# A change to a kernel

A Trainium2 kernel in raw Bass. Each change is traced through the code before it is run; then its result is given, and at the end why.

## The inputs

From the reference program:

~~~python
kernel_name = 'mk_xattn_ffn_d2_seqx_r4_4503e3'
~~~

The reference program's inputs, by name, type and shape:

~~~text
x: float32 [2, 512, 512]
ctx_2048: float32 [2, 1024, 512]
L0_ffn_gate_w: float32 [8, 512]
L0_ffn_w1: float32 [8, 512, 1024]
L0_ffn_w2: float32 [8, 1024, 512]
L0_ffn_w3: float32 [8, 512, 1024]
L1_xattn_Wq: float32 [512, 512]
L1_xattn_bq: float32 [512]
L1_xattn_Wkv: float32 [512, 1024]
L1_xattn_bkv: float32 [1024]
L1_xattn_Wp: float32 [512, 512]
L1_xattn_bp: float32 [512]
L1_ffn_w_gate: float32 [2048, 512]
L1_ffn_w_up: float32 [2048, 512]
L1_ffn_w_down: float32 [512, 2048]
L1_ffn_ln_weight: float32 [2048]
~~~

## The kernel

This version passes the check below. Parts that the changes do not touch are left out, as marked.

~~~python
from contextlib import ExitStack
import concourse.bass as bass
from concourse import mybir
F32 = mybir.dt.float32
BF16 = mybir.dt.bfloat16
F16 = mybir.dt.float16
I16 = mybir.dt.int16
I32 = mybir.dt.int32
U8 = mybir.dt.uint8
ALU = mybir.AluOpType
ACT = mybir.ActivationFunctionType
X = mybir.AxisListType.X
BYTES = {F32: 4, I32: 4, BF16: 2, F16: 2, I16: 2, U8: 1}
P = 128
B, SQ, SK, D = 2, 512, 1024, 512
H, HD = 16, 32
T = B * SQ
NT = T // P
NC = B * SK // P
KC = D // P
# ... lines 21 to 25 left out
UNITS = B * H
QT, KT = SQ // P, SK // P
HALF = KT - QT
WID = [SQ if k < HALF else SQ - P * (k - HALF) for k in range(KT)]
OFF = [sum(WID[:k]) for k in range(KT)]
NP = sum(WID)
KBLK, QBLK = 4, 5
# ... lines 33 to 38 stand in the diff
SCALE = float(HD) ** -0.5
LN_EPS, RMS_EPS = 1e-5, 1e-6
CONSTS = 13
V_STEPS = 5
LN_STEPS = 3 * NT + 6
R_ASSIGNED, R_STEPS = 17, 36
F_STEPS_Q = 7 + 2 * NT
# ... lines 46 to 59 stand in the diff
        pe.wait_ge(ready, base + t + 1)
        if t >= 2:
            pe.wait_ge(copied, t - 1)
        for c in range(KC):
            ins = pe.transpose(banks[t % 2][:, c * P:(c + 1) * P], rows[:, t, c * P:(c + 1) * P], ident)
        ins.then_inc(turned, 1)
def program(nc, x, ctx_in, gate_w, w1, w2, w3, Wq, bq, Wkv, bkv, Wp, bp, w_gate, w_up, w_down, ln_w, out, stop=99):
    with ExitStack() as stack:
        def sem(name):
            return stack.enter_context(nc.semaphore(name))
        ARENA = 207 * 1024
        arena = stack.enter_context(nc.sbuf_tensor("arena", [P, ARENA], U8))
        scores = stack.enter_context(nc.psum_tensor("scores", [P, 4 * 512], F32))
        bank4 = stack.enter_context(nc.psum_tensor("bank4", [P, 512], F32))
        bank5 = stack.enter_context(nc.psum_tensor("bank5", [P, 512], F32))
        bank6 = stack.enter_context(nc.psum_tensor("bank6", [P, 512], F32))
        bank7 = stack.enter_context(nc.psum_tensor("bank7", [P, 512], F32))
        class Region:
            def __init__(self, start, end=ARENA):
                self.at, self.end = start, end
            def take(self, dtype, *shape):
                n = BYTES[dtype]
                for s in shape:
                    n *= s
                view = arena[:, self.at:self.at + n].bitcast(dtype)
                self.at += (n + 31) // 32 * 32
                assert self.at <= self.end, "the region is full"
                names = "abcdef"[:len(shape)]
                if len(shape) > 1:
                    sizes = {names[i]: shape[i] for i in range(len(shape))}
                    view = view.rearrange(f"p ({' '.join(names)}) -> p {' '.join(names)}", **sizes)
                return view
# ... lines 92 to 100 left out
        idb = keep.take(BF16, P)
# ... lines 102 to 115 left out
        wkv_loaded = sem("wkv_loaded")
        ctx_loaded = [sem(f"ctx_loaded{a}") for a in range(2)]
        ctx_turned, ctxT_ready = sem("ctx_turned"), sem("ctxT_ready")
        c1_done, cr_done, c2_done, c3_done = (sem(n) for n in ("c1_done", "cr_done", "c2_done", "c3_done"))
        k_proj, v_proj, kf_done, vf_done = (sem(n) for n in ("k_proj", "v_proj", "kf_done", "vf_done"))
# ... lines 121 to 123 left out
        k_turned, kT_ready = sem("k_turned"), sem("kT_ready")
        kst_stored = [sem(f"kst_stored{a}") for a in range(2)]
        ones_set = sem("ones_set")
        v_step, vmax_ready = sem("v_step"), sem("vmax_ready")
        rk = Region(base)
        kvrow = rk.take(BF16, B, H, KT, KROW)
        after_kvrow = rk.at
        wkv = rk.take(F32, KC, 2 * D)
        bkv_row = rk.take(F32, 2 * D)
        cin = [rk.take(F32, D) for _ in range(2)]
        cT = [rk.take(F32, KC, P) for _ in range(2)]
        cr = rk.take(F32, D)
        kf, kx, kr, kd, kqr = (rk.take(F32, H, HD) for _ in range(5))
        kam, ks, kinv = (rk.take(F32, H) for _ in range(3))
        krow = [rk.take(BF16, H, 3, HD) for _ in range(2)]
        kTbuf = [rk.take(BF16, H, P) for _ in range(2)]
        vf = rk.take(F32, NC, D)
        vam = kf.rearrange("p a b -> p (a b)")
# ... lines 142 to 151 stand in the diff
        eP = ra.take(F32, NP)
        p1 = ra.take(F16, NP)
        p2 = ra.take(F16, NP)
        mx = ra.take(F32, QT)
        mr = ra.take(F32, QT)
        mparts = ra.take(BF16, QT, 4)
        osum = ra.take(F32, QT, HD)
        rl = ra.take(F32, QT)
        rm = Region(base)
        wbuf = [(rm.take(F32, 2, KC, EH), rm.take(F32, EC, D)) for _ in range(2)]
        xsin = [rm.take(F32, D) for _ in range(2)]
# ... lines 163 to 228 left out
        def context_parts(u):
            rows = kvrow.rearrange("p b h t c -> p b h (t c)")
            view = rows[:, bass.ds(u // KT, 1), :, bass.ds((u % KT) * KROW, KBLK * HD)]
            return view.rearrange("p b h (c d) -> p (b h) c d", d=HD)
        def by_head(row):
            return row.rearrange("p (h d) -> p h d", h=H)
        def each(col, shape):
            return col.rearrange("p (n o) -> p n o", o=1).broadcast_to([P] + shape)
        x_t = x.rearrange("b (t p) d -> p (b t) d", p=P)
        out_t = out.rearrange("b (t p) d -> p (b t) d", p=P)
# ... lines 239 to 247 stand in the diff
        att_added = sem("att_added")
        gw_loaded, xs_zeroed = sem("gw_loaded"), sem("xs_zeroed")
        zero_made = sem("zero_made")
# ... lines 251 to 261 left out
        y_stored = [sem(f"y_stored{a}") for a in range(2)]
# ... lines 263 to 267 left out
        qst_stored = [sem(f"qst_stored{a}") for a in range(2)]
# ... lines 269 to 282 left out
        f_var, f_std = sem("f_var"), sem("f_std")
        stored = sem("stored")
# ... lines 285 to 294 stand in the diff
                sp.dma_start(cin[a], ctx_t[bass.ds(u, 1)].rearrange("a p d -> p (a d)")).then_inc(ctx_loaded[a], 16)
# ... lines 296 to 301 stand in the diff
                    sp.dma_start(out_t[:, t, :], xres[:, t, :]).then_inc(stored, 16)
                sp.wait_ge(stored, 16 * NT)
# ... lines 304 to 309 left out
            with sp.register("expert") as expert:
                def load_slot(u, a, k, first, last):
                    sp.reg_load(expert, slot_e[0:1, bass.ds(u, 1)])
# ... lines 313 to 322 stand in the diff
                    sp.dma_start(wbuf[a][1], w2[bass.ds(e, 1)].rearrange("e (k p) n -> p (e k) n", p=P)).then_inc(w_loaded[a], 16)
                sweep(sp, SLOTS, load_slot)
# ... lines 325 to 332 left out
            sp.dma_start(bq_row, bq.partition_broadcast(P)).then_inc(wq_loaded, 16)
            sp.dma_start(wp_sb, Wp.rearrange("(k p) n -> p k n", p=P)).then_inc(wp_loaded, 16)
            sp.dma_start(bp_row, bp.partition_broadcast(P)).then_inc(wp_loaded, 16)
            for a in range(2):
# ... lines 337 to 343 stand in the diff
            sweep(sp, H, load_head)
            if stop < 5:
# ... lines 346 to 351 left out
            sp.dma_start(lnw, ln_w.partition_broadcast(P)).then_inc(lnw_loaded, 16)
# ... lines 353 to 363 left out
        def _(pool):
# ... lines 365 to 384 left out
            pool.memset(kvrow[:, :, :, :, KBLK * HD:KROW].rearrange("p b h t c -> p (b h t) c"), 1.0).then_inc(ones_set, 1)
            def store_k(u, a, k, first, last):
                pool.wait_ge(kT_ready, 2 * u + 2)
                pool.dma_start(kst_d[:, :, bass.ds(u * P, P)].rearrange("h r n -> r h n"), kTbuf[a][0:K3]).then_inc(kst_stored[a], 16)
            sweep(pool, NC, store_k)
            pool.wait_ge(v_step, 1)
            pool.partition_all_reduce(svrow, vam, P, bass.bass_isa.ReduceOp.absmax).then_inc(vmax_ready, 1)
            pool.wait_ge(v_step, V_STEPS)
# ... lines 393 to 399 stand in the diff
            pool.memset(zero, 0.0).then_inc(zero_made, 1)
            pool.wait_ge(r_step, R_STEPS)
            pool.wait_ge(xs_zeroed, 16 * SLOTS)
            for t in range(NT):
                for j in range(2):
                    pool.indirect_dma_start(xs_d, bass.IndirectOffsetOnAxis(ap=posi[:, j, t:t + 1], axis=0), xn[:, t, :], None).then_inc(scattered, 16)
            def store_y(u, a, k, first, last):
                pool.wait_ge(y_ready, at(u))
                pool.dma_start(ys_d[bass.ds(u * P, P), :], yb[a]).then_inc(y_stored[a], 16)
            sweep(pool, SLOTS, store_y)
            for a, m in ((0, (SLOTS + 1) // 2), (1, SLOTS // 2)):
                pool.wait_ge(y_stored[a], 16 * m)
            for t in range(NT):
                for j in range(2):
                    pool.indirect_dma_start(grow[2 * t + j], None, ys_d, bass.IndirectOffsetOnAxis(ap=posi[:, j, t:t + 1], axis=0)).then_inc(gathered[t], 16)
            if stop < 3:
                return
            def store_q(u, a, k, first, last):
                pool.wait_ge(qT_ready, 2 * u + 2)
                pool.dma_start(qst_d[:, :, bass.ds(u * P, P)].rearrange("h r n -> r h n"), qTbuf[a][0:K3]).then_inc(qst_stored[a], 16)
            sweep(pool, NT, store_q)
# ... lines 421 to 427 stand in the diff
            if stop < 5:
                return
            for w in range(3):
                pool.wait_ge(fw_sum, w + 1)
                pool.partition_all_reduce(wst[:, 3 + w:4 + w], wst[:, w:w + 1], P, bass.bass_isa.ReduceOp.add).then_inc(fw_all, 1)
        @block.tensor
        def _(pe):
# ... lines 435 to 456 stand in the diff
                else:
                    pe.wait_ge(kf_done, at(u - 1))
                for c in range(KC):
                    ins = pe.matmul(scores[:, 0:D], cT[a][:, c], wkv[:, c, 0:D], start=c == 0, stop=c == KC - 1)
                ins.then_inc(k_proj, 1)
                if not first:
                    pe.wait_ge(vf_done, at(u - 1))
# ... lines 464 to 511 stand in the diff
                    pe.wait_ge(m_ready, at(u))
                if not (first and k < 2):
                    pe.wait_ge(exp_done, KT * u + k - 1)
                else:
                    pe.wait_ge(kT_ready, 2 * NC)
# ... lines 517 to 563 stand in the diff
                smax(0, 0, t)
            turn_m(0, 0)
            sweep(pe, UNITS, att_unit)
# ... lines 567 to 569 left out
            pe.wait_ge(m_ready, UNITS)
            pe.wait_ge(exp_done, UNITS * KT)
            pe.wait_ge(rl_done, UNITS)
            for c in range(KC):
                ins = pe.transpose(bank6[:, c * E:(c + 1) * E], gw[0:E, c * P:(c + 1) * P], idf[0:E, 0:E])
# ... lines 575 to 631 left out
            def turn_q(u, a, first):
# ... lines 633 to 635 left out
                for g, bank in enumerate((bank4, bank5)):
                    view = bank[:].bitcast(BF16)
# ... lines 638 to 660 left out
            def a1_turn(h, a, t, first):
                i = t % 2
                pe.wait_ge(p_ready, 8 * h + t + 1)
                for g, (bank, copied) in enumerate(((bank4, pT_lo), (bank5, pT_hi))):
# ... lines 665 to 668 left out
                    view = bank[:].bitcast(BF16)
                    for c in range(8):
                        ins = pe.transpose(view[:, c * P:(c + 1) * P], p16[i][:, (8 * g + c) * P:(8 * g + c + 1) * P].bitcast(BF16), idb)
                    ins.then_inc(p_turned, 1)
            def a1_pv(h, a, t, first):
                i = t % 2
                bank = (bank6, bank7)[a]
                pe.wait_ge(pT_lo, 8 * h + t + 1)
# ... lines 677 to 683 stand in the diff
                ins.then_inc(av_done, 1)
            def a1_head(h, a, k, first, last):
                for t in range(NT):
                    if t < NT - 2:
                        a1_scores(h, a, t + 2, False)
                    elif not last:
# ... lines 690 to 705 left out
            for t in range(NT):
# ... lines 707 to 712 left out
                bank = (bank4, bank5)[t % 2]
# ... lines 714 to 717 left out
            for t in range(NT):
                pe.wait_ge(oT_ready, at(t))
                bank = (bank6, bank7)[t % 2]
# ... lines 721 to 728 left out
            for w in range(3):
                pe.wait_ge(fw_int, 2 * w + 2)
                rows = wint if w < 2 else wint.rearrange("p (o c) n -> p o (c n)", o=KC)
                for o in range(FC if w < 2 else KC):
                    cols = KC if w < 2 else FC
                    for c0 in range(0, cols, 8 if w == 2 else 4):
                        bank = (bank4, bank5)[g % 2]
# ... lines 736 to 739 left out
                        view = bank[:].bitcast(BF16)
# ... lines 741 to 744 left out
            for t in range(NT):
                pe.wait_ge(f_step, F_STEPS_Q)
                bank = (bank6, bank7)[t % 2]
# ... lines 748 to 751 left out
                view = bank[:].bitcast(BF16)
# ... lines 753 to 768 left out
            for t in range(NT):
                pe.wait_ge(f2_step, 2 * t + 2)
                for g, bank in enumerate((bank4, bank5)):
                    if t:
                        pe.wait_ge(fhT_ready, 2 * (t - 1) + g + 1)
                    view = bank[:].bitcast(BF16)
                    for c in range(8):
                        ins = pe.transpose(view[:, c * P:(c + 1) * P], hqr[:, (8 * g + c) * P:(8 * g + c + 1) * P], idb)
                    ins.then_inc(fh_turned, 1)
                pe.wait_ge(fhT_ready, 2 * t + 2)
                bank = (bank6, bank7)[t % 2]
                if t >= 2:
                    pe.wait_ge(fout_done, t - 1)
                for c in range(FC):
                    ins = pe.matmul(bank[:, :], hqT[:, c], wdT[:, c], start=c == 0, stop=c == FC - 1)
# ... lines 784 to 792 stand in the diff
                parts = context_parts(u)
                act.activation(parts[:, :, 0:3:2], cin[a].rearrange("p (h o d) -> p h o d", h=H, o=1).broadcast_to([P, H, 2, HD]),
# ... lines 795 to 810 stand in the diff
                                   bank[:].bitcast(BF16)[0:K3, :], ACT.Copy).then_inc(kT_ready, 1)
            act.preload_act_table(ACT.Copy)
            sweep(act, NC, kv_tile)
# ... lines 814 to 816 left out
            std(1)
            for b in range(B):
# ... lines 819 to 834 stand in the diff
                    for j in (2 * g, 2 * g + 1):
                        if j == 2 * g and not first:
# ... lines 837 to 856 stand in the diff
                return
            def copy_rows(dst, turned, ready, banks):
                for t in range(NT):
                    act.wait_ge(turned, at(t))
                    act.activation(dst[:, :, t * P:(t + 1) * P], banks[t % 2][:].rearrange("p (c n) -> p c n", c=KC), ACT.Copy).then_inc(ready, 1)
# ... lines 862 to 865 left out
            def slot(u, a, k, first, last):
                for half in range(2):
                    if not first:
                        act.wait_ge(h_done, 2 * (u - 1) + half + 1)
                    act.wait_ge(up_done, 2 * u + half + 1)
# ... lines 871 to 877 stand in the diff
            sweep(act, SLOTS, slot)
            if stop < 3:
                return
# ... lines 881 to 887 stand in the diff
                                   bank[:].bitcast(BF16)[0:K3, :], ACT.Copy).then_inc(qT_ready, 1)
            def exp_tile(h, a, t, first):
# ... lines 890 to 896 stand in the diff
            def a1_head(h, a, k, first, last):
                for t in range(NT):
                    if t < NT - 1:
                        exp_tile(h, a, t + 1, first)
                    elif not last:
                        exp_tile(h + 1, 1 - a, 0, False)
                    act.wait_ge(p_turned, 2 * (8 * h + t) + 2)
                    act.activation(pT[t % 2][:, 8:16].rearrange("p c n -> p (c n)"), bank5[:].bitcast(I16), ACT.Copy).then_inc(pT_hi, 1)
# ... lines 905 to 911 left out
            for w in range(3):
                for o in range(FC if w < 2 else KC):
                    for c0 in range(1 if w < 2 else 2):
                        act.wait_ge(fw_turned, at(g))
                        bank = (bank4, bank5)[g % 2][:].bitcast(BF16)
# ... lines 917 to 939 left out
            for t in range(NT):
                for g, bank in enumerate((bank4, bank5)):
                    act.wait_ge(fh_turned, 2 * t + g + 1)
                    act.activation(hqT[:, 8 * g:8 * g + 8].rearrange("p c n -> p (c n)"), bank[:].bitcast(BF16), ACT.Copy).then_inc(fhT_ready, 1)
        @block.vector
        def _(dve):
            def kv_tile(u, a, k, first, last):
                parts = context_parts(u)
                dve.wait_ge(c1_done, at(u))
                if not first:
                    dve.wait_ge(c3_done, at(u - 1))
                dve.tensor_tensor(by_head(cr), by_head(cin[a]), parts[:, :, 0], ALU.subtract).then_inc(cr_done, 1)
                dve.wait_ge(k_proj, at(u))
# ... lines 953 to 960 stand in the diff
                dve.tensor_scalar(ks, kam, 1.0 / 127.0, 1e-8, ALU.mult, ALU.max).then_inc(ks_done, 1)
                dve.wait_ge(ks_done, at(u))
                dve.reciprocal(kinv, ks).then_inc(kinv_done, 1)
                dve.wait_ge(kinv_done, at(u))
                dve.tensor_tensor(kx, kf, each(kinv, [H, HD]), ALU.mult).then_inc(kx_done, 1)
                dve.wait_ge(kx_done, at(u))
# ... lines 967 to 972 stand in the diff
                dve.wait_ge(kd_done, at(u))
                dve.tensor_tensor(kqr, kd, krow[a][:, :, 0], ALU.subtract).then_inc(kqr_done, 1)
                dve.wait_ge(kq2_done, at(u))
                dve.wait_ge(kqr_done, at(u))
                dve.tensor_tensor(krow[a][:, :, 2], kqr, krow[a][:, :, 1], ALU.subtract).then_inc(krow_ready, 1)
            sweep(dve, NC, kv_tile)
            dve.wait_ge(vf_done, NC)
            dve.tensor_reduce(vam, vf.rearrange("p t d -> p d t"), X, ALU.max, apply_absolute_value=True).then_inc(v_step, 1)
# ... lines 981 to 986 left out
            dve.tensor_tensor(vf, vf, vinv.rearrange("p (o d) -> p o d", o=1).broadcast_to([P, NC, D]), ALU.mult).then_inc(v_step, 1)
            dve.wait_ge(v_step, 4)
            dve.tensor_scalar(vint, vf, MAGIC, MAGIC, ALU.add, ALU.subtract).then_inc(v_step, 1)
# ... lines 990 to 1000 left out
            def layer_norm(j, dst):
# ... lines 1002 to 1015 left out
                for t in range(NT):
                    dve.tensor_scalar(dst[:, t], xres[:, t], ln_t[:, 1, t:t + 1], ln_t[:, 5, t:t + 1], ALU.mult, ALU.add).then_inc(ln_step, 1)
# ... lines 1018 to 1020 left out
            for a in range(2):
                dve.wait_ge(kst_stored[a], 16 * (NC // 2))
            dve.wait_ge(v_step, V_STEPS)
            dve.wait_ge(krow_ready, NC)
            layer_norm(0, xn0)
            for b in range(B):
                s = slice(b * QT, (b + 1) * QT)
                rows = xn0[:, s].rearrange("p t (h d) -> p t h d", h=H)
                rest = qr[:, s].rearrange("p t (h d) -> p t h d", h=H)
# ... lines 1030 to 1051 stand in the diff
                dve.reduce_max(mx[:, t:t + 1], scores[:, s:s + 512 + (t + 1) * P], X).then_inc(max_done, 1)
            def split_m(u, first):
                dve.wait_ge(max_done, QT * u + QT)
                if not first:
                    dve.wait_ge(m_turned, at(u - 1))
                dve.tensor_scalar(mparts[:, :, 0], mx, -1.0, None, ALU.mult).then_inc(m_step, 1)
                dve.wait_ge(m_step, 4 * u + 1)
                dve.scalar_tensor_tensor(mr, mx, -1.0, mparts[:, :, 0], ALU.mult, ALU.subtract).then_inc(m_step, 1)
                dve.wait_ge(m_step, 4 * u + 2)
                dve.tensor_copy(mparts[:, :, 1], mr).then_inc(m_step, 1)
                dve.wait_ge(m_step, 4 * u + 3)
                dve.tensor_tensor(mparts[:, :, 2], mr, mparts[:, :, 1], ALU.subtract).then_inc(m_step, 1)
            def rest_of_p(u, g):
                s, e = OFF[2 * g], OFF[2 * g + 1] + WID[2 * g + 1]
                dve.wait_ge(p1_done, 4 * u + g + 1)
                dve.tensor_tensor(p2[:, s:e], eP[:, s:e], p1[:, s:e], ALU.subtract).then_inc(p2_done, 1)
            def finish_unit(u, first):
                dve.wait_ge(pv_done, at(u))
                if not first:
                    dve.wait_ge(o_done, at(u - 1))
                dve.tensor_reduce(osum, bank7[:, 0:4 * 97].rearrange("p (t c) -> p t c", t=QT)[:, :, 0:K3].rearrange("p t (c d) -> p t d c", d=HD),
                                  X, ALU.add).then_inc(osum_done, 1)
                dve.reciprocal(rl, bank7[:, 96:4 * 97:97]).then_inc(rl_done, 1)
                dve.wait_ge(osum_done, at(u))
                dve.wait_ge(rl_done, at(u))
                dve.tensor_tensor(oatt.rearrange("p b h t d -> p (b h) t d")[:, bass.ds(u, 1)].rearrange("p u t d -> p (u t) d"),
# ... lines 1078 to 1087 stand in the diff
                rest_of_p(u, 1)
                if not last:
                    take_max(u + 1, 0)
# ... lines 1091 to 1103 stand in the diff
            split_m(0, True)
            sweep(dve, UNITS, att_unit)
            dve.wait_ge(o_done, UNITS)
            for t in range(NT):
                dve.tensor_tensor(by_head(xres[:, t]), by_head(xres[:, t]), oatt[:, t // QT, :, t % QT], ALU.add).then_inc(att_added, 1)
# ... lines 1109 to 1115 left out
            dve.tensor_copy(gwT.rearrange("p c e -> p (c e)"), bank6[:, 0:KC * E]).then_inc(gwT_ready, 1)
# ... lines 1117 to 1225 left out
            def finish_head(h, a):
                bank = (bank6, bank7)[a]
# ... lines 1228 to 1360 left out
~~~

## The check

Each version is built for the chip and then run in the instruction-level simulator with its race detector on. The run must end, and the outputs must be finite and agree with the reference within bounds. A version can fail by a data race, a semaphore race, a deadlock, NaN or inf, wrong values, a read of memory that it has not written, or a refusal by the build. The simulator fills memory that was never written with NaN and refuses most reads of bytes that still belong to an earlier tile. The race detector takes semaphore waits and drains, with what follows from them, as order. Queue order serves between TensorE's matmuls and transposes, except in the row-tile case below; on another engine it does not order a compute instruction's write after an earlier compute instruction's read, whatever the distance. It also counts as data races, when nothing orders them, two engines on one PSUM bank and 32-partition quadrant, reads included; two matmuls from different row tiles of one tiling mode into one bank and quadrant; and two Pool instructions in which different Q7 cores both read or both write the same 16 partitions, the cores being counted from each operand's start partition. A wait on an engine's compute instruction covers its earlier compute instructions. Most reads of SBUF or PSUM bytes last written under another tensor's name are refused, padding included.

## Change 1, to the kernel above

~~~diff
--- before.py
+++ after.py
@@ -33,6 +33,7 @@
 KROW = KBLK * HD + 2
 QROW = QBLK * HD
 K3 = 3 * HD
+K2 = 2 * HD
 MAGIC = 12582912.0
 LN255 = 5.541263545158426
 MASKED = -1.0e30
@@ -46,14 +47,17 @@
 FW_GROUPS = 2 * FC + 2 * KC
 def at(u):
     return u + 1
+def past(u, n):
+    return not isinstance(u, int) or u >= n
 def sweep(eng, n, body):
-    body(0, 0, 0, True, n == 1)
-    pairs = (n - 2) // 2
-    if pairs > 0:
-        with eng.Fori(0, pairs) as i:
+    for u in range(2):
+        body(u, u, 0, u == 0, u == n - 1)
+    pairs = max((n - 3) // 2, 0)
+    if pairs:
+        with eng.Fori(1, pairs + 1) as i:
+            body(2 * i, 0, i, False, False)
             body(2 * i + 1, 1, i, False, False)
-            body(2 * i + 2, 0, i + 1, False, False)
-    for u in range(1 + 2 * max(pairs, 0), n):
+    for u in range(2 + 2 * pairs, n):
         body(u, u % 2, u // 2, False, u == n - 1)
 def turn_rows(pe, rows, ready, base, turned, copied, banks, ident):
     for t in range(NT):
@@ -142,10 +146,12 @@
         ra = Region(after_kvrow)
         qrow = ra.take(BF16, B, H, QT, QROW)
         kst = [ra.take(BF16, KT, KROW) for _ in range(2)]
+        vst = [ra.take(BF16, KT, KROW) for _ in range(2)]
         qst = [ra.take(BF16, QT, QROW) for _ in range(2)]
         kA = [ra.take(BF16, SK) for _ in range(2)]
-        kB = [ra.take(BF16, SK) for _ in range(2)]
-        qAB = [ra.take(BF16, 2, SQ) for _ in range(2)]
+        kC = [ra.take(BF16, SK) for _ in range(2)]
+        qA = [ra.take(BF16, SQ) for _ in range(2)]
+        qC = [ra.take(BF16, SQ) for _ in range(2)]
         oatt = ra.take(F32, B, H, QT, HD)
         xn0 = oatt.rearrange("p b h t d -> p (b h t d)").rearrange("p (t d) -> p t d", t=NT)
         qr = Region(ra.at).take(F32, NT, D)
@@ -239,9 +245,10 @@
         ctx_t = ctx_in.rearrange("b (t p) d -> (b t) p d", p=P)
         ln_step, ln_var, ln_std = sem("ln_step"), sem("ln_var"), sem("ln_std")
         qs1, qs_r, qs2, qs3 = (sem(n) for n in ("qs1", "qs_r", "qs2", "qs3"))
-        staged = sem("staged")
-        ka_turned, kb_turned, q_turned, m_turned = (sem(n) for n in ("ka_turned", "kb_turned", "q_turned", "m_turned"))
-        ka_ready, kb_ready, qab_ready, m_ready = (sem(n) for n in ("ka_ready", "kb_ready", "qab_ready", "m_ready"))
+        qrow_ready = sem("qrow_ready")
+        k_staged, v_in, q_staged = ([sem(f"{n}{a}") for a in range(2)] for n in ("k_staged", "v_in", "q_staged"))
+        k0_turned, q_turned, m_turned = (sem(n) for n in ("k0_turned", "q_turned", "m_turned"))
+        ka_ready, kc_ready, q_ready, m_ready = (sem(n) for n in ("ka_ready", "kc_ready", "q_ready", "m_ready"))
         smax_done, max_done, m_step = sem("smax_done"), sem("max_done"), sem("m_step")
         st_done, exp_done, p1_done, p2_done = (sem(n) for n in ("st_done", "exp_done", "p1_done", "p2_done"))
         pv_done, osum_done, rl_done, o_done = (sem(n) for n in ("pv_done", "osum_done", "rl_done", "o_done"))
@@ -285,10 +292,8 @@
         block = stack.enter_context(nc.Block())
         @block.sync
         def _(sp):
-            sp.dma_start(wkv, Wkv.rearrange("(k p) n -> p k n", p=P)).then_inc(wkv_loaded, 16)
-            sp.dma_start(bkv_row, bkv.partition_broadcast(P)).then_inc(wkv_loaded, 16)
             def load_ctx(u, a, k, first, last):
-                if not first:
+                if past(u, 2):
                     sp.wait_ge(ctx_turned, at(u - 2))
                     sp.wait_ge(c1_done, at(u - 2))
                     sp.wait_ge(cr_done, at(u - 2))
@@ -296,6 +301,19 @@
             sweep(sp, NC, load_ctx)
             for b in range(B):
                 sp.dma_start(xres[:, b * QT:(b + 1) * QT, :], x_t[:, b * QT:(b + 1) * QT, :]).then_inc(x_loaded[b], 16)
+            sp.wait_ge(qrow_ready, 1)
+            k_rows = kvrow.rearrange("p b h t c -> p (b h) (t c)")
+            q_rows = qrow.rearrange("p b h t c -> p (b h) (t c)")
+            def stage_unit(u, a, k, first, last):
+                if past(u, 2):
+                    sp.wait_ge(k0_turned, at(u - 2))
+                    sp.wait_ge(q_turned, at(u - 2))
+                sp.dma_start(kst[a].rearrange("p t c -> p (t c)"), k_rows[:, bass.ds(u, 1)].rearrange("p u c -> p (u c)")).then_inc(k_staged[a], 16)
+                sp.dma_start(qst[a].rearrange("p t c -> p (t c)"), q_rows[:, bass.ds(u, 1)].rearrange("p u c -> p (u c)")).then_inc(q_staged[a], 16)
+                if past(u, 2):
+                    sp.wait_ge(pv_done, at(u - 2))
+                sp.dma_start(vst[a].rearrange("p t c -> p (t c)"), k_rows[:, bass.ds(u, 1)].rearrange("p u c -> p (u c)")).then_inc(v_in[a], 16)
+            sweep(sp, UNITS, stage_unit)
             if stop < 2:
                 for t in range(NT):
                     sp.wait_ge(fout_done, at(t))
@@ -313,10 +331,10 @@
                     e = sp.snap(expert)
                     if first:
                         sp.wait_ge(scattered, 16 * 2 * NT)
-                    else:
+                    if past(u, 2):
                         sp.wait_ge(xs_turned, at(u - 2))
                     sp.dma_start(xsin[a], xs_d[bass.ds(u * P, P), :]).then_inc(xs_loaded[a], 16)
-                    if not first:
+                    if past(u, 2):
                         sp.wait_ge(y_done, at(u - 2))
                     sp.dma_start(wbuf[a][0][:, 0], w1[bass.ds(e, 1)].rearrange("e (k p) n -> p (e k) n", p=P)).then_inc(w_loaded[a], 16)
                     sp.dma_start(wbuf[a][0][:, 1], w3[bass.ds(e, 1)].rearrange("e (k p) n -> p (e k) n", p=P)).then_inc(w_loaded[a], 16)
@@ -337,7 +355,7 @@
                 sp.wait_ge(qst_stored[a], 16 * (NT // 2))
                 sp.wait_ge(kst_stored[a], 16 * (NC // 2))
             def load_head(u, a, k, first, last):
-                if not first:
+                if past(u, 2):
                     sp.wait_ge(s_done, 16 * (u - 1))
                 sp.dma_start(khead[a][0:K3, :], kst_d[bass.ds(u, 1)].rearrange("h r n -> r (h n)")).then_inc(k_loaded[a], 16)
                 sp.dma_start(qhead[a][0:K3, :], qst_d[bass.ds(u, 1)].rearrange("h r n -> r (h n)")).then_inc(k_loaded[a], 16)
@@ -393,7 +411,7 @@
             for a in range(2):
                 pool.wait_ge(kst_stored[a], 16 * (NC // 2))
             for a in range(2):
-                pool.memset(kA[a][K3:K3 + 3, :], 1.0).then_inc(ones_set, 1)
+                pool.memset(kC[a][K2:K2 + 3, :], 1.0).then_inc(ones_set, 1)
             if stop < 2:
                 return
             pool.wait_ge(att_added, NT)
@@ -421,7 +439,7 @@
             def stage_v(u, a, k, first, last):
                 if first:
                     pool.wait_ge(moe_added, 2 * NT)
-                else:
+                if past(u, 2):
                     pool.wait_ge(av_done, 8 * (u - 1))
                 pool.tensor_copy(vhead[a], vint[:, :, bass.ds(u * HD, HD)]).then_inc(v_staged, 1)
             sweep(pool, H, stage_v)
@@ -435,22 +453,26 @@
             pe.wait_ge(consts_made, CONSTS)
             def turn_k(u, a):
                 pe.wait_ge(krow_ready, at(u))
-                pe.wait_ge(kT_ready, 2 * u)
+                if past(u, 1):
+                    pe.wait_ge(kT_ready, 2 * u)
                 for g, bank in enumerate((bank4, bank5)):
                     view = bank[:].bitcast(BF16)
                     for h in range(8):
                         ins = pe.transpose(view[0:K3, h * P:(h + 1) * P],
                                            krow[a][:, 8 * g + h].rearrange("p c d -> p (c d)"), idb)
                     ins.then_inc(k_turned, 1)
-            def kv_tile(u, a, k, first, last):
+            def turn_ctx(u, a, k):
                 pe.wait_ge(ctx_loaded[a], 16 * (k + 1))
-                if not first:
+                if past(u, 1):
                     pe.wait_ge(ctxT_ready, at(u - 1))
                 for c in range(KC):
                     ins = pe.transpose(bank6[:, c * P:(c + 1) * P], cin[a][:, c * P:(c + 1) * P], idf)
                 ins.then_inc(ctx_turned, 1)
-                if not first:
-                    turn_k(u - 1, 1 - a)
+            def kv_tile(u, a, k, first, last):
+                if first:
+                    turn_ctx(0, 0, 0)
+                if not last:
+                    turn_ctx(u + 1, 1 - a, k + a)
                 pe.wait_ge(ctxT_ready, at(u))
                 if first:
                     pe.wait_ge(wkv_loaded, 32)
@@ -464,48 +486,48 @@
                 for c in range(KC):
                     ins = pe.matmul(scores[:, D:2 * D], cT[a][:, c], wkv[:, c, D:2 * D], start=c == 0, stop=c == KC - 1)
                 ins.then_inc(v_proj, 1)
+                if not first:
+                    turn_k(u - 1, 1 - a)
                 if last:
                     turn_k(u, a)
             sweep(pe, NC, kv_tile)
-            def prep_turn(what, u, b, first):
+            def turn_keys(u, a, k):
+                pe.wait_ge(k_staged[a], 16 * (k + 1))
+                if past(u, 1):
+                    pe.wait_ge(m_ready, at(u - 1))
+                else:
+                    pe.wait_ge(ctxT_ready, at(NC - 1))
                 view = bank6[:].bitcast(BF16)
-                if what == "ka":
-                    pe.wait_ge(staged, 2 * u + 2)
-                    if first:
-                        pe.wait_ge(ctxT_ready, at(NC - 1))
-                    else:
-                        pe.wait_ge(m_ready, at(u - 1))
-                    for t in range(KT):
-                        ins = pe.transpose(view[0:K3, t * P:(t + 1) * P], kst[b][:, t, 0:K3], idb)
-                    ins.then_inc(ka_turned, 1)
-                elif what == "kb":
-                    pe.wait_ge(ka_ready, at(u))
-                    for t in range(KT):
-                        ins = pe.transpose(view[0:K3, t * P:(t + 1) * P], kst[b][:, t, HD:HD + K3], idb)
-                    ins.then_inc(kb_turned, 1)
-                elif what == "q":
-                    pe.wait_ge(kb_ready, at(u))
-                    for g in range(2):
-                        for t in range(QT):
-                            ins = pe.transpose(view[0:K3, (g * QT + t) * P:(g * QT + t + 1) * P],
-                                               qst[b][:, t, 2 * g * HD:2 * g * HD + K3], idb)
-                    ins.then_inc(q_turned, 1)
+                for t in range(KT):
+                    ins = pe.transpose(view[:, t * P:(t + 1) * P], kst[a][:, t, 0:P], idb)
+                ins.then_inc(k0_turned, 1)
+            def turn_queries(u, a, k):
+                pe.wait_ge(q_staged[a], 16 * (k + 1))
+                pe.wait_ge(ka_ready, at(u))
+                pe.wait_ge(kc_ready, at(u))
+                view = bank6[:].bitcast(BF16)
+                for t in range(QT):
+                    pe.transpose(view[:, t * P:(t + 1) * P], qst[a][:, t, HD:HD + P], idb)
+                for t in range(QT):
+                    ins = pe.transpose(view[0:K2, SQ + t * P:SQ + (t + 1) * P], qst[a][:, t, 0:K2], idb)
+                ins.then_inc(q_turned, 1)
             def smax(u, b, t):
                 s = 1024 * (t % 2)
                 if t == 0:
-                    pe.wait_ge(qab_ready, at(u))
-                if not (isinstance(u, int) and u == 0 and t < 2):
+                    pe.wait_ge(q_ready, 2 * u + 1)
+                if past(u, 1) or t >= 2:
                     pe.wait_ge(max_done, QT * u + t - 1)
-                q = qAB[b][0:K3, 0, t * P:(t + 1) * P]
-                pe.matmul(scores[:, s:s + 512], q, kA[b][0:K3, 0:512], start=True, stop=True)
+                q = qA[b][:, t * P:(t + 1) * P]
+                pe.matmul(scores[:, s:s + 512], q, kA[b][:, 0:512], start=True, stop=True)
                 n = (t + 1) * P
-                pe.matmul(scores[:, s + 512:s + 512 + n], q, kA[b][0:K3, 512:512 + n], start=True, stop=False)
+                pe.matmul(scores[:, s + 512:s + 512 + n], q, kA[b][:, 512:512 + n], start=True, stop=False)
                 pe.matmul(scores[:, s + 512 + n - P:s + 512 + n], idb, mask_q, start=False, stop=True).then_inc(smax_done, 1)
             def turn_m(u, b):
                 pe.wait_ge(m_step, 4 * u + 4)
+                pe.wait_ge(q_ready, 2 * u + 2)
                 view = bank6[:].bitcast(BF16)
                 for t in range(QT):
-                    ins = pe.transpose(view[K3:K3 + 3, t * P:(t + 1) * P], mparts[:, t, 0:3], idb)
+                    ins = pe.transpose(view[K2:K2 + 3, t * P:(t + 1) * P], mparts[:, t, 0:3], idb)
                 ins.then_inc(m_turned, 1)
             def st(u, a, k, first):
                 if k == 0:
@@ -517,47 +539,51 @@
                 bank = (bank4, bank5)[k % 2]
                 w = WID[k]
                 diag = k >= HALF
-                pe.matmul(bank[:, 0:w], kA[a][0:K3 + 3, k * P:(k + 1) * P], qAB[a][0:K3 + 3, 0, SQ - w:SQ], start=True, stop=False)
-                ins = pe.matmul(bank[:, 0:w], kB[a][0:K3, k * P:(k + 1) * P], qAB[a][0:K3, 1, SQ - w:SQ], start=False, stop=not diag)
+                pe.matmul(bank[:, 0:w], kA[a][:, k * P:(k + 1) * P], qA[a][:, SQ - w:SQ], start=True, stop=False)
+                ins = pe.matmul(bank[:, 0:w], kC[a][0:K2 + 3, k * P:(k + 1) * P], qC[a][0:K2 + 3, SQ - w:SQ], start=False, stop=not diag)
                 if diag:
                     ins = pe.matmul(bank[:, 0:P], idb, mask_k, start=False, stop=True)
                 ins.then_inc(st_done, 1)
-            def pv(u, a, k, first):
-                if k == 0 and not first:
-                    pe.wait_ge(rl_done, at(u - 1))
+            def pv(u, a, k, r, first):
+                if k == 0:
+                    pe.wait_ge(v_in[a], 16 * (r + 1))
+                    if not first:
+                        pe.wait_ge(rl_done, at(u - 1))
                 if k % 2 == 0:
                     pe.wait_ge(p2_done, 4 * u + k // 2 + 1)
                     pe.wait_ge(p1_done, 4 * u + k // 2 + 1)
                 for t in range(max(0, k - HALF), QT):
                     c = OFF[k] + (t * P - (SQ - WID[k]))
                     for part in (p1, p2):
-                        ins = pe.matmul(bank7[:, t * 97:t * 97 + 97], part[:, c:c + P], kst[a][:, k, HD:HD + 97],
+                        ins = pe.matmul(bank7[:, t * 97:t * 97 + 97], part[:, c:c + P], vst[a][:, k, HD:HD + 97],
                                         start=(k == 0 and t == 0 and part is p1), stop=(k == KT - 1 and t == QT - 1 and part is p2),
                                         skip_group_check=True)
                 if k == KT - 1:
                     ins.then_inc(pv_done, 1)
-            def att_unit(u, a, k, first, last):
+            def att_unit(u, a, r, first, last):
                 b = 1 - a
-                if not last:
-                    prep_turn("ka", u + 1, b, False)
                 st(u, a, 0, first); st(u, a, 1, first)
                 if not last:
-                    prep_turn("kb", u + 1, b, False)
+                    turn_keys(u + 1, b, r + a)
                 st(u, a, 2, first); st(u, a, 3, first)
                 if not last:
-                    prep_turn("q", u + 1, b, False)
+                    turn_queries(u + 1, b, r + a)
                 st(u, a, 4, first); st(u, a, 5, first)
                 if not last:
                     smax(u + 1, b, 0); smax(u + 1, b, 1)
+                pv(u, a, 0, r, first); pv(u, a, 1, r, first)
                 st(u, a, 6, first); st(u, a, 7, first)
                 if not last:
-                    smax(u + 1, b, 2); smax(u + 1, b, 3)
-                for j in range(KT):
-                    pv(u, a, j, first)
+                    smax(u + 1, b, 2)
+                pv(u, a, 2, r, first); pv(u, a, 3, r, first)
+                if not last:
+                    smax(u + 1, b, 3)
+                pv(u, a, 4, r, first); pv(u, a, 5, r, first)
                 if not last:
                     turn_m(u + 1, b)
-            for what in ("ka", "kb", "q"):
-                prep_turn(what, 0, 0, True)
+                pv(u, a, 6, r, first); pv(u, a, 7, r, first)
+            turn_keys(0, 0, 0)
+            turn_queries(0, 0, 0)
             pe.wait_ge(vf_done, NC)
             pe.wait_ge(ones_set, 3)
             for t in range(QT):
@@ -677,7 +703,7 @@
                 pe.wait_ge(pT_hi, 8 * h + t + 1)
                 if t == 0:
                     pe.wait_ge(v_staged, at(h))
-                    if not first:
+                    if past(h, 2):
                         pe.wait_ge(a_post, 3 * (h - 1))
                 for c in range(NC):
                     ins = pe.matmul(bank[:, t * HD:(t + 1) * HD], pT[i][:, c], vhead[a][:, c], start=c == 0, stop=c == NC - 1)
@@ -784,9 +810,18 @@
                 ins.then_inc(fdown_done, 1)
         @block.scalar
         def _(act):
-            def kv_tile(u, a, k, first, last):
+            act.dma_start(wkv, Wkv.rearrange("(k p) n -> p k n", p=P)).then_inc(wkv_loaded, 16)
+            act.dma_start(bkv_row, bkv.partition_broadcast(P)).then_inc(wkv_loaded, 16)
+            def copy_ctx(u, a):
+                if past(u, 2):
+                    act.wait_ge(v_proj, at(u - 2))
                 act.wait_ge(ctx_turned, at(u))
                 act.activation(cT[a].rearrange("p c n -> p (c n)"), bank6[:, :], ACT.Copy).then_inc(ctxT_ready, 1)
+            def kv_tile(u, a, k, first, last):
+                if first:
+                    copy_ctx(0, 0)
+                if not last:
+                    copy_ctx(u + 1, 1 - a)
                 act.wait_ge(ctx_loaded[a], 16 * (k + 1))
                 if first:
                     act.wait_ge(ones_set, 1)
@@ -795,16 +830,17 @@
                                ACT.Copy).then_inc(c1_done, 1)
                 act.wait_ge(cr_done, at(u))
                 act.activation(parts[:, :, 1], by_head(cr), ACT.Copy).then_inc(c2_done, 1)
-                if not first:
-                    copy_kT(u - 1, 1 - a, k - 1 + a)
                 act.wait_ge(kd_done, at(u))
                 act.activation(krow[a][:, :, 0], kd, ACT.Copy).then_inc(kq1_done, 1)
                 act.wait_ge(kqr_done, at(u))
                 act.activation(krow[a][:, :, 1], kqr, ACT.Copy).then_inc(kq2_done, 1)
+                if not first:
+                    copy_kT(u - 1, 1 - a, k - 1 + a)
                 if last:
                     copy_kT(u, a, k)
             def copy_kT(u, a, k):
-                act.wait_ge(kst_stored[a], 16 * k)
+                if past(u, 2):
+                    act.wait_ge(kst_stored[a], 16 * k)
                 for g, bank in enumerate((bank4, bank5)):
                     act.wait_ge(k_turned, 2 * u + g + 1)
                     act.activation(kTbuf[a][0:K3, 8 * g:8 * g + 8].rearrange("p h n -> p (h n)"),
@@ -819,16 +855,16 @@
                 act.wait_ge(ln_step, LN_STEPS - NT + (b + 1) * QT)
                 rows = xn0[:, b * QT:(b + 1) * QT].rearrange("p t (h d) -> p t h d", h=H)
                 parts = qrow[:, b].rearrange("p h t (c d) -> p t h c d", d=HD)
-                for blk in (0, 1, 4):
+                for blk in (2, 3, 4):
                     act.activation(parts[:, :, :, blk], rows, ACT.Copy).then_inc(qs1, 1)
                 act.wait_ge(qs_r, b + 1)
-                act.activation(parts[:, :, :, 2], qr[:, b * QT:(b + 1) * QT].rearrange("p t (h d) -> p t h d", h=H), ACT.Copy).then_inc(qs2, 1)
-            def copy_turned(u, b, turned, dst, ready):
-                act.wait_ge(turned, at(u))
-                act.activation(dst[b][0:K3, :], bank6[:].bitcast(BF16)[0:K3, :], ACT.Copy).then_inc(ready, 1)
+                act.activation(parts[:, :, :, 1], qr[:, b * QT:(b + 1) * QT].rearrange("p t (h d) -> p t h d", h=H), ACT.Copy).then_inc(qs2, 1)
+            def copy_keys(u, b):
+                act.wait_ge(k0_turned, at(u))
+                act.activation(kA[b], bank6[:].bitcast(BF16), ACT.Copy).then_inc(ka_ready, 1)
             def copy_m(u, b):
                 act.wait_ge(m_turned, at(u))
-                act.activation(qAB[b][K3:K3 + 3, 0, :], bank6[:].bitcast(BF16)[K3:K3 + 3, 0:SQ], ACT.Copy).then_inc(m_ready, 1)
+                act.activation(qC[b][K2:K2 + 3, :], bank6[:].bitcast(BF16)[K2:K2 + 3, 0:SQ], ACT.Copy).then_inc(m_ready, 1)
             def att_unit(u, a, k, first, last):
                 b = 1 - a
                 for g in range(4):
@@ -837,20 +873,17 @@
                             act.wait_ge(p2_done, 4 * (u - 1) + g + 1)
                         act.wait_ge(st_done, KT * u + j + 1)
                         act.activation(eP[:, OFF[j]:OFF[j] + WID[j]], (bank4, bank5)[j % 2][:, 0:WID[j]], ACT.Exp, scale=SCALE).then_inc(exp_done, 1)
+                    if g == 0 and not last:
+                        copy_keys(u + 1, b)
                     if g == 0 and not first:
                         act.wait_ge(pv_done, at(u - 1))
                     act.wait_ge(exp_done, KT * u + 2 * g + 2)
                     s, e = OFF[2 * g], OFF[2 * g + 1] + WID[2 * g + 1]
                     act.activation(p1[:, s:e], eP[:, s:e], ACT.Copy).then_inc(p1_done, 1)
-                    if g == 0 and not last:
-                        copy_turned(u + 1, b, ka_turned, kA, ka_ready)
-                    if g == 1 and not last:
-                        copy_turned(u + 1, b, kb_turned, kB, kb_ready)
                 if not last:
                     copy_m(u + 1, b)
             act.preload_act_table(ACT.Exp)
-            copy_turned(0, 0, ka_turned, kA, ka_ready)
-            copy_turned(0, 0, kb_turned, kB, kb_ready)
+            copy_keys(0, 0)
             copy_m(0, 0)
             sweep(act, UNITS, att_unit)
             if stop < 2:
@@ -871,7 +904,8 @@
                     act.activation(sg[:, half * 512:half * 512 + 512], scores[:, half * 512:half * 512 + 512], ACT.Silu).then_inc(silu_done, 1)
                 act.wait_ge(h_turned, 2 * u + 1)
                 act.activation(hT[:, 0:4].rearrange("p c n -> p (c n)"), bank4[:, :], ACT.Copy).then_inc(hT0_ready, 1)
-                act.wait_ge(y_stored[a], 16 * k)
+                if past(u, 2):
+                    act.wait_ge(y_stored[a], 16 * k)
                 act.wait_ge(y_done, at(u))
                 act.activation(yb[a], bank7[:, :], ACT.Copy).then_inc(y_ready, 1)
             act.preload_act_table(ACT.Silu)
@@ -881,7 +915,8 @@
             std(3)
             copy_rows(XT3, x3_turned, x3T_ready, (bank4, bank5))
             for u in range(NT):
-                act.wait_ge(qst_stored[u % 2], 16 * (u // 2))
+                if u >= 2:
+                    act.wait_ge(qst_stored[u % 2], 16 * (u // 2))
                 for g, bank in enumerate((bank4, bank5)):
                     act.wait_ge(q3_turned, 2 * u + g + 1)
                     act.activation(qTbuf[u % 2][0:K3, 8 * g:8 * g + 8].rearrange("p h n -> p (h n)"),
@@ -890,7 +925,7 @@
                 i, n = t % 2, 8 * h + t
                 if not (first and t < 2):
                     act.wait_ge(p_turned, 2 * n - 2)
-                if t == 0 and not first:
+                if t == 0 and past(h, 2):
                     act.wait_ge(a_post, 3 * (h - 1))
                 act.wait_ge(bias_ready, n + 1)
                 act.activation(p16[i], ssb[i], ACT.Exp, bias=ebias[i], scale=-1.0, accum_out=rsum[a][:, t:t + 1]).then_inc(p_ready, 1)
@@ -953,8 +988,6 @@
                 if first:
                     dve.wait_ge(wkv_loaded, 32)
                 dve.tensor_tensor(kf.rearrange("p h d -> p (h d)"), scores[:, 0:D], bkv_row[:, 0:D], ALU.add).then_inc(kf_done, 1)
-                dve.wait_ge(v_proj, at(u))
-                dve.tensor_tensor(vf[:, bass.ds(u, 1)].rearrange("p u d -> p (u d)"), scores[:, D:2 * D], bkv_row[:, D:2 * D], ALU.add).then_inc(vf_done, 1)
                 dve.wait_ge(kf_done, at(u))
                 dve.tensor_reduce(kam, kf, X, ALU.max, apply_absolute_value=True).then_inc(kam_done, 1)
                 dve.wait_ge(kam_done, at(u))
@@ -967,6 +1000,8 @@
                 dve.tensor_scalar(kr, kx, MAGIC, MAGIC, ALU.add, ALU.subtract).then_inc(kr_done, 1)
                 dve.wait_ge(kr_done, at(u))
                 dve.tensor_tensor(kd, kr, each(ks, [H, HD]), ALU.mult).then_inc(kd_done, 1)
+                dve.wait_ge(v_proj, at(u))
+                dve.tensor_tensor(vf[:, bass.ds(u, 1)].rearrange("p u d -> p (u d)"), scores[:, D:2 * D], bkv_row[:, D:2 * D], ALU.add).then_inc(vf_done, 1)
                 dve.wait_ge(c2_done, at(u))
                 dve.tensor_tensor(parts[:, :, 3], by_head(cr), parts[:, :, 1], ALU.subtract).then_inc(c3_done, 1)
                 dve.wait_ge(kq1_done, at(u))
@@ -1030,22 +1065,22 @@
                 parts = qrow[:, b].rearrange("p h t (c d) -> p t h c d", d=HD)
                 dve.wait_ge(qs1, 3 * b + 1)
                 dve.wait_ge(ln_step, LN_STEPS)
-                dve.tensor_tensor(rest, rows, parts[:, :, :, 0], ALU.subtract).then_inc(qs_r, 1)
+                dve.tensor_tensor(rest, rows, parts[:, :, :, 2], ALU.subtract).then_inc(qs_r, 1)
                 dve.wait_ge(qs2, b + 1)
                 dve.wait_ge(qs_r, b + 1)
-                dve.tensor_tensor(parts[:, :, :, 3], rest, parts[:, :, :, 2], ALU.subtract).then_inc(qs3, 1)
+                dve.tensor_tensor(parts[:, :, :, 0], rest, parts[:, :, :, 1], ALU.subtract).then_inc(qs3, 1)
             dve.wait_ge(qs3, B)
             dve.wait_ge(qs1, 3 * B)
             dve.wait_ge(c3_done, NC)
             dve.wait_ge(c2_done, NC)
-            def stage(u, b):
-                dve.tensor_copy(kst[b].rearrange("p t c -> p (t c)"),
-                                kvrow.rearrange("p b h t c -> p (b h) (t c)")[:, bass.ds(u, 1)].rearrange("p u c -> p (u c)")).then_inc(staged, 1)
-                dve.tensor_copy(qst[b].rearrange("p t c -> p (t c)"),
-                                qrow.rearrange("p b h t c -> p (b h) (t c)")[:, bass.ds(u, 1)].rearrange("p u c -> p (u c)")).then_inc(staged, 1)
+            dve.memset(rl, 1.0).then_inc(qrow_ready, 1)
+            def copy_keys(u, b):
+                dve.wait_ge(k0_turned, at(u))
+                dve.tensor_copy(kC[b][0:K2], bank6[:].bitcast(BF16)[0:K2, :]).then_inc(kc_ready, 1)
             def copy_q(u, b):
                 dve.wait_ge(q_turned, at(u))
-                dve.tensor_copy(qAB[b][0:K3].rearrange("p g n -> p (g n)"), bank6[:].bitcast(BF16)[0:K3, :]).then_inc(qab_ready, 1)
+                dve.tensor_copy(qA[b], bank6[:].bitcast(BF16)[:, 0:SQ]).then_inc(q_ready, 1)
+                dve.tensor_copy(qC[b][0:K2], bank6[:].bitcast(BF16)[0:K2, SQ:2 * SQ]).then_inc(q_ready, 1)
             def take_max(u, t):
                 s = 1024 * (t % 2)
                 dve.wait_ge(smax_done, QT * u + t + 1)
@@ -1078,10 +1113,10 @@
                                   osum, each(rl, [QT, HD]), ALU.mult).then_inc(o_done, 1)
             def att_unit(u, a, k, first, last):
                 b = 1 - a
+                if not last:
+                    copy_keys(u + 1, b)
                 if not first:
-                    dve.wait_ge(pv_done, at(u - 1))
-                if not last:
-                    stage(u + 1, b)
+                    finish_unit(u - 1, not past(u, 2))
                 rest_of_p(u, 0)
                 if not last:
                     copy_q(u + 1, b)
@@ -1091,13 +1126,14 @@
                 rest_of_p(u, 2)
                 if not last:
                     take_max(u + 1, 1)
+                    take_max(u + 1, 2)
                 rest_of_p(u, 3)
                 if not last:
-                    take_max(u + 1, 2)
                     take_max(u + 1, 3)
                     split_m(u + 1, False)
-                finish_unit(u, first)
-            stage(0, 0)
+                else:
+                    finish_unit(u, False)
+            copy_keys(0, 0)
             copy_q(0, 0)
             for t in range(QT):
                 take_max(0, t)
~~~

### Trace

1. The hunks in order.
- `K2 = 64`; `past(u, n)`; `sweep` peels u = 0, 1, loops pairs (2i, 2i+1), then a tail.
- New SBUF: `vst`, `kC`, `qA`, `qC`; `kB`, `qAB` go.
- New semaphores `qrow_ready`, `k_staged`, `v_in`, `q_staged`, `k0_turned`, `kc_ready`, `q_ready`.
- SP: the `wkv` load moves to ACT; `stage_unit` stages `kst`, `qst`, `vst` by DMA; waits guarded by `past(u, 2)`.
- Pool: ones go to `kC[a][64:67]`.
- PE: `turn_ctx` one tile ahead; `turn_keys`, `turn_queries` (bank6); `smax`, `st`, `pv` on the new operands; `att_unit` reordered.
- ACT: `copy_ctx`, `copy_kT` moved, q blocks reordered, `copy_keys` (bank6 to `kA`), `copy_m` to `qC`.
- DVE: the `vf` add moves later; `memset(rl)` signals `qrow_ready`; `copy_keys` (bank6 to `kC`), `copy_q` in two parts; `finish_unit` deferred by one unit.

2. `sweep`. n = 16: u = 0, 1; pairs = 6, i = 1..6 gives u = 2..13; tail 14, 15 with k = 7. n = 32: pairs = 14, u = 2..29, tail 30, 31. In every case k = u // 2 and a = u % 2. For the next unit, `k + a` is (u+1) // 2: u = 0 gives 0, u = 1 gives 1, u = 2 gives 1. Each unit is visited once with the right slot count.

3. Removed waits. The guards drop waits such as `ctx_turned >= at(u - 2)` at u = 1 (value 0), `kst_stored >= 16 * 0`, `s_done >= 0`, `a_post >= 0`. All dropped thresholds are 0. With u = 1 now a Python int and u = 0 as `first`, nothing with a positive count is lost.

4. Context phase, bank6 and `cT`. `turn_ctx(u+1)` waits `ctxT_ready >= u+1`, the copy of tile u, before it rewrites bank6. `copy_ctx(u)` waits `v_proj >= u-1`, the last matmul that reads `cT[a]` for tile u-2. Is there a cycle? `copy_ctx(u+1)` needs `v_proj >= u`, given in PE trip u-1, and `ctx_turned >= u+2`, given at the top of PE trip u. That needs `ctx_loaded` for u+1, whose SP waits are `ctx_turned`, `c1_done`, `cr_done >= u`, from PE's `turn_ctx(u-1)` and from trip u-1 of ACT and DVE. All look backward. `turn_k(u-1)` waits `kT_ready >= 2(u-1)`, from `copy_kT(u-2)` at the end of ACT trip u-1, which needs only `turn_k(u-2)`. No cycle. The `vf` read of bank1 stays behind `v_proj` and ahead of PE's `vf_done >= u` wait. The guard on rewriting `krow[a]` lies in lines left out.

5. Staging DMAs. `qrow_ready` comes from a DVE memset behind `qs3 >= B`, `qs1 >= 3B`, `c3_done`, `c2_done >= NC` and `kst_stored`; a wait on it covers DVE's earlier instructions and what they waited for. `kst[a]`, `qst[a]` are rewritten after `k0_turned`, `q_turned >= u-1`, `vst[a]` after `pv_done >= u-1`. Each slot has its own semaphore with one DMA in flight. `turn_keys(u+1)` runs in unit u and needs SP past unit u's `vst` wait, `pv_done >= u-1`, from unit u-2: already given. The write of `rl` precedes the first `reciprocal` through SP and `pv_done`.

6. Space. Added per partition: `vst` 2 × 2080, `kC` replaces `kB`, `qA` + `qC` 4 × 1024 replaces 2 × 2048. Growth is 4160 bytes; `base` is in lines left out, so no total is formed.

7. Values. Context blocks are [c1, c2, c1, c3]. Query blocks become [q3, q2, q1, q1, q1]. `qA` takes blocks 1..4, [q2, q1, q1, q1], against `kA` rows [c1, c2, c1, c3]: q2c1 + q1c2 + q1c1 + q1c3. `qC` takes [q3, q2] against `kC[0:64]` = [c1, c2]: q3c1 + q2c2, plus ones times −max on rows 64:67. The six products match a three-part split. The transpose output at partition 64 and the memset at partition 64 start on a quadrant edge.

8. bank6 after `turn_keys`. PE: `pe.transpose(view[:, t * P:(t + 1) * P], kst[a][:, t, 0:P], idb)` for t = 0..7 fills 1024 bf16 columns, the whole 2 KiB bank, partitions 0..127, then `then_inc(k0_turned, 1)`. Two readers follow.
- ACT: `act.wait_ge(k0_turned, at(u))`, then `act.activation(kA[b], bank6[:].bitcast(BF16), ACT.Copy)`, quadrants 0..3.
- DVE: `dve.wait_ge(k0_turned, at(u))`, then `dve.tensor_copy(kC[b][0:K2], bank6[:].bitcast(BF16)[0:K2, :])`, quadrants 0 and 1.
Is one ordered against the other? For u = 0 both wait `k0_turned >= 1`. DVE's `copy_keys(0, 0)` follows the memset, and ACT's instructions known to it end at `qs1`, `qs2`; it has no wait on `ka_ready`. ACT's `copy_keys(0, 0)` follows `preload_act_table` and waits on nothing of DVE after `qs_r`; it has no wait on `kc_ready`. Only PE waits on both, in `turn_queries`, after the fact. The printed lines cover both paths without a gap: ACT's last copy into `parts` runs straight into `copy_keys(0, 0)`, and DVE's memset into its own.

9. Does reading only make this harmless? The Trainium skill, page "PSUM — Partial Sum Buffer", states that any two engines on one bank and quadrant collide, a ScalarE read with a VectorE read included, and that colliding readers get wrong data. The check counts this pair as a race. Both engines read bank6, quadrants 0 and 1, released by the same increment. In the old code bank6 had one reader per turn: ACT for keys, DVE for queries. The pair is unordered on every schedule, first at unit 0.

10. Later units. In unit u, ACT's `copy_keys(u+1)` stands after exps 0 and 1, behind `p2_done` of unit u-1; DVE's stands at the top of its unit u. Those waits refer to DVE work before its `copy_keys(u+1)`, so the pair repeats for all 32 units.

11. Remaining attention order. `turn_queries` waits `ka_ready` and `kc_ready`; `turn_m` waits `q_ready >= 2u+2`, both `copy_q` reads; `turn_keys` waits `m_ready >= u`. `pv(u, 0)` waits `rl_done >= u`, from `finish_unit(u-1)` at the top of DVE unit u, which needs `turn_keys(u+1)` and `pv_done >= u`, both earlier on PE. `smax(u+1, 2)` needs `take_max(u+1, 0)`, after `rest_of_p(u, 1)`; `smax(u+1, 3)` needs `take_max(u+1, 1)`, after `rest_of_p(u, 2)`, whose `p1` needs only `st` 4 and 5. `turn_m(u+1)` needs `split_m`, after `rest_of_p(u, 3)`, which needs `st` 6 and 7, already issued. These chains all resolve. In `finish_unit`, `not past(u, 2)` is True only for unit 0.

12. Weighing. The context phase, staging, counts and products hold on the printed lines. The ScalarE read and VectorE read of bank6 after `k0_turned >= 1` have no wait between them and share quadrants 0 and 1. This is certain on every schedule and is met at attention unit 0, before any output is written. A build refusal over 4160 more bytes would come earlier but is not shown by the printed lines. The forecast is a data race of the PSUM bank kind.

Verdict before the run: it fails with a data race (chance of passing: 4 in 100).

### Result

The version failed with a data race.

~~~text
PsumBankConflict: PSUM bank conflict (core 0): Activation READ(bank6) and the earlier DVE READ(bank6) both use PSUM bank 6, partitions 0-31, and nothing orders them: the earlier instruction is DVE instruction #234 and engine Activation is only synchronized with DVE instructions through #233.
Prior Instruction I-7260 : DVE TensorCopy wait:S[k0_turned]>=1 out=[dt.bfloat16@arena_set+79984:[[105984, 64], [1, 1024]]] in=[dt.bfloat16@bank6_set:[[1024, 64], [1, 1024]]]  update:S[kc_ready]++1
Current Instruction I-5840 : ACT Activation wait:S[k0_turned]>=1 out=[dt.bfloat16@arena_set+77936:[[105984, 128], [1, 1024]]] in=[dt.bfloat16@bank6_set:[[1024, 128], [1, 1024]], 0, 1, 0] func=ActivationFunctionType.Copy  update:S[ka_ready]++1
~~~

## Trying a fix

Steps 8 and 9 found it: DVE #234 is `copy_keys(0, 0)` into `kC[0]`, I-5840 the ACT copy into `kA[0]`, both released by `k0_turned` >= 1. Making DVE wait for `ka_ready` supplies the missing order in every unit.

~~~diff
--- before.py
+++ after.py
@@ -1077,4 +1077,5 @@
             def copy_keys(u, b):
                 dve.wait_ge(k0_turned, at(u))
+                dve.wait_ge(ka_ready, at(u))
                 dve.tensor_copy(kC[b][0:K2], bank6[:].bitcast(BF16)[0:K2, :]).then_inc(kc_ready, 1)
             def copy_q(u, b):
~~~

ACT raises `ka_ready` once per unit, so `at(u)` places each VectorE read after the matching ScalarE read, and PE already waits for both. The new wait needs only exps 0 and 1 and earlier `p2_done`; ACT copies the keys before its `pv_done` wait, so no cycle forms. `turn_m` and `copy_q` are already separated through PE. A second fault hidden by the early stop, perhaps in left-out lines, is the main risk. Chance of passing: 82 in 100.

The patched version passed the check.

The run confirms that one added DVE wait orders the two reads and that no cycle or second fault shows in the check; the patched version was not run on a chip. It cures the fault and keeps the change. It gives up the overlap of the two key copies, and, except in the last unit, which copies no keys, DVE's `finish_unit(u - 1)` now also stands behind exps 0 and 1 of unit u. DVE's `k0_turned` wait has become redundant.

## Why change 1 failed

Two engines may not use one PSUM bank and quadrant without order, reads included. The check applies this rule, and the Trainium skill, page "PSUM — Partial Sum Buffer", states it too: a ScalarE read against a VectorE read raised the collision error in 20 of 20 executes. On a chip the reads could return wrong data whenever they overlap, which one increment releasing both makes likely. Before the change, PE's `kb_ready` wait stood between ACT's key copies and DVE's query copy.

The trace in hindsight. Steps 8 and 9 decided it. One clause of step 8 is too strong: ACT's `copy_keys(0, 0)` does wait on DVE after `qs_r`, because `k0_turned` follows PE's `k_staged` wait, SP's staging DMA and `qrow_ready`, so ACT is ordered behind DVE's memset. That agrees with the message's #233 and stops one instruction short of the copy, so the verdict stands. The run got past the build, so the space doubt of steps 6 and 12, over 2 × 2080 = 4160 added bytes, is settled.

Step 4 is wrong that the guard on rewriting `krow[a]` lies in left-out lines. It is printed: `copy_kT(u-2)`, at the end of ACT trip u-1, waits `k_turned` for tile u-2 before ACT writes `krow[a]` in trip u, and DVE's write follows `kq2_done`. Step 4 also says that `copy_kT(u-2)` needs only `turn_k(u-2)`; from the third tile on it waits `kst_stored[a]` too, for the store of tile u-4, which looks backward as well, so no cycle follows.

Step 10's repeat of the pair in later units was not shown, since the failing run stopped at unit 0. The trace named no second fault, and the patched version met none in the check.

To carry over. When a change gives a PSUM bank a second reader on another engine, check that the two reads are ordered against each other or lie in different quadrants; both waiting on the producer's semaphore orders neither against the other.
